# A change to a kernel

A Trainium2 kernel in raw Bass. Each change is traced through the code before it is run; then its result is given, and at the end why.

## The inputs

From the reference program:

~~~python
kernel_name = 'mk_vit_tower_postln_d4_tok_img768_r4_2fa9ba'
~~~

The reference program's inputs, by name, type and shape:

~~~text
x: float32 [64, 3, 96, 96]
L0_tok_W_proj: float32 [192, 768]
L0_tok_b_proj: float32 [192]
L0_attn_W_up: float32 [192, 576]
L0_attn_conv_w: float32 [288, 1, 4]
L0_attn_conv_b: float32 [288]
L0_attn_Wq: float32 [288, 288]
L0_attn_Wk: float32 [288, 288]
L0_attn_Wv: float32 [288, 288]
L0_attn_Wi: float32 [864, 8]
L0_attn_bi: float32 [8]
L0_attn_Wf: float32 [864, 8]
L0_attn_bf: float32 [8]
L0_attn_norm_w: float32 [288]
L0_attn_skip: float32 []
L0_attn_W_down: float32 [288, 192]
L0_ffn_w_in: float32 [1024, 192]
L0_ffn_g_in: float32 [192]
L0_ffn_w_out: float32 [192, 512]
L0_ffn_g_out: float32 [512]
L1_attn_w_qkv: float32 [576, 192]
L1_attn_b_qkv: float32 [576]
L1_attn_w_proj: float32 [192, 192]
L1_attn_b_proj: float32 [192]
L1_attn_projection: float32 [64, 16]
L1_ffn_ln1_g: float32 [192]
L1_ffn_ln1_b: float32 [192]
L1_ffn_qkv_w: float32 [192, 576]
L1_ffn_qkv_b: float32 [576]
L1_ffn_proj_w: float32 [192, 192]
L1_ffn_proj_b: float32 [192]
L1_ffn_ln2_g: float32 [192]
L1_ffn_ln2_b: float32 [192]
L1_ffn_gate_w: float32 [192, 8]
L1_ffn_w1: float32 [8, 192, 768]
L1_ffn_b1: float32 [8, 768]
L1_ffn_w2: float32 [8, 768, 192]
L1_ffn_b2: float32 [8, 192]
L2_attn_W_mem: float32 [192, 204]
L2_attn_conv_k: float32 [4, 1, 204]
L2_attn_W_q: float32 [192, 768]
L2_attn_theta_d_raw: float32 [1, 1, 12, 16, 4]
L2_attn_decay_slopes: float32 [12]
L2_attn_score_scale: float32 [12]
L2_attn_tanh_scale: float32 [12]
L2_attn_W_re: float32 [12, 16, 96]
L2_attn_W_im: float32 [12, 16, 96]
L2_attn_norm_scale: float32 [1, 1, 12, 16]
L2_attn_gate_W: float32 [192, 12]
L2_attn_gate_b: float32 [12]
L2_attn_skip_down_W: float32 [192, 48]
L2_attn_skip_up_W: float32 [48, 1152]
L2_attn_highway_scale: float32 [1, 1, 12, 1]
L2_attn_out_W: float32 [576, 192]
L2_ffn_gate_w: float32 [16, 192]
L2_ffn_shared_wg: float32 [2, 192, 768]
L2_ffn_shared_wu: float32 [2, 192, 768]
L2_ffn_shared_wd: float32 [2, 768, 192]
L2_ffn_wg: float32 [16, 192, 768]
L2_ffn_wu: float32 [16, 192, 768]
L2_ffn_wd: float32 [16, 768, 192]
L3_attn_w_in: float32 [576, 192]
L3_attn_w_out: float32 [192, 192]
L3_ffn_router_w: float32 [192, 8]
L3_ffn_wi: float32 [8, 192, 768]
L3_ffn_wo: float32 [8, 768, 192]
~~~

## The kernel

This version passes the check below. Parts that the changes do not touch are left out, as marked.

~~~python
from contextlib import ExitStack
import concourse.bass as bass
from concourse import mybir
F32 = mybir.dt.float32
BF16 = mybir.dt.bfloat16
ALU = mybir.AluOpType
ACT = mybir.ActivationFunctionType
AX = mybir.AxisListType.X
AXY = mybir.AxisListType.XY
D = 192
CH = 96
IMG = 36
T = 3 * IMG
NT = 22
G = 2
NP = NT // G
C = G * T
# ... lines 18 to 20 left out
BLOCK = 128
# ... lines 22 to 24 left out
class Lane:
# ... lines 26 to 31 left out
    def then(self, ins, sem=None):
        if sem is None:
# ... lines 34 to 43 left out
class Stage:
    def __init__(self, nc, name, cst):
        self.nc, self.name, self.ctx = nc, name, ExitStack()
        self.psum, self.bank, self.cst = cst.get("psum"), 0, cst
        self.own, self.before = [], cst.get("semaphores", [])
# ... lines 49 to 54 left out
    def sb(self, name, shape, dt=F32):
        return self.ctx.enter_context(self.nc.sbuf_tensor(f"{self.name}_{name}", shape, dt))
    def ps(self, shape):
        size = 1
        for n in shape[1:]:
            size *= n
        banks = self.psum[:, self.bank:self.bank + size // 512, :].rearrange("p a n -> p (a n)")
        self.bank += size // 512
        assert self.bank <= 8
        if len(shape) == 3:
            return banks.rearrange("p (a b) -> p a b", b=shape[2])
        return banks.rearrange("p (a b c) -> p a b c", b=shape[2], c=shape[3])
# ... lines 67 to 85 left out
        self.nc, self.ctx, self.cst = nc, ExitStack(), cst
        self.A, self.plans = A, plans
# ... lines 88 to 98 left out
    def sb(self, name, shape, dt=F32):
        return self.ctx.enter_context(self.nc.sbuf_tensor(f"ahead_{self.key}_{name}", shape, dt))
def bcast(ap, n):
    return bass.AP(tensor=ap.tensor, offset=ap.offset, ap=[[0, n]] + list(ap.ap))
def credit(eng, *sems):
    for s in sems:
        eng.sem_inc(s, 1)
def fetch(pool, h, hx, it, done, fetched):
    pool.wait_ge(done, it + 1)
    pool.tensor_copy(hx[:], h[:, bass.ds(it * G, G), :]).then_inc(fetched, 1)
def turn_pair(pe, out, hx, ident):
    for c in range(2):
        for u in range(G):
            last = pe.transpose(out[0:CH, c, u * T:(u + 1) * T], hx[:, u, c * CH:(c + 1) * CH], ident[0:T, 0:T])
    return last
# ... lines 114 to 119 stand in the diff
    then(dve.tensor_tensor(tmp, tmp, v, ALU.mult))
    then(dve.tensor_scalar(tmp, tmp, -0.5, 1.5, ALU.mult, ALU.add))
    then(dve.tensor_tensor(r, r, tmp, ALU.mult))
class Norm:
    def __init__(self, S, h, hx):
        self.h, self.hx, self.count = h, hx, NP + 1
        self.st = S.sb("nst", [T, NT, 6])
# ... lines 127 to 129 left out
    def add(self, L, y, x=None):
        dve = L.eng
        L.then(dve.tensor_tensor(self.h[:, bass.ds(L.it * G, G), :], (x or self.hx)[:], y, ALU.add))
        L.end()
        for u in range(G):
            t = bass.ds(L.it * G + u, 1)
            ins = dve.bn_stats(self.st[:, t, :].rearrange("p a n -> p (a n)"), self.h[:, t, :].rearrange("p a n -> p (a n)"))
        ins.then_inc(self.done, 1)
    def finish_vector(self, dve, eps=LN_EPS):
        dve.wait_ge(self.done, self.count)
        for t in range(NT):
            ins = dve.bn_aggr(self.mv[:, t, :], self.st[:, t, :])
# ... lines 142 to 153 left out
class TileLane(Lane):
    def __init__(self, eng, chain, it, u):
        self.eng, self.chain, self.n, self.it, self.u = eng, chain, 0, it, u
        self.now, self.last = eng.snap(it * G + u + 1), None
    def settle(self):
        if self.last:
            self.eng.wait_ge(*self.last)
            self.last = None
def step(lanes, make, sem=None, need=()):
    for L in lanes:
        L.need(*need)
        L.settle()
        ins = make(L.u)
        if sem is None:
# ... lines 168 to 170 left out
        else:
            ins.then_inc(sem, 1)
            L.last = (sem, L.now)
class TileNorm(Norm):
# ... lines 175 to 177 left out
    def add(self, L, y, x=None):
# ... lines 179 to 183 left out
        dve.bn_stats(self.st[:, t, :].rearrange("p a n -> p (a n)"), ht).then_inc(self.done, 1)
def fetch_tile(pool, h, hx, it, u, done, fetched):
    pool.wait_ge(done, it * G + u + 1)
    pool.tensor_copy(hx[:, u, :], h[:, bass.ds(it * G + u, 1), :].rearrange("p a n -> p (a n)")).then_inc(fetched, 1)
def fetch_tiles(pool, h, hx, read, fetched):
    for u in range(G):
        pool.tensor_copy(hx[:, u, :], h[:, u, :]).then_inc(fetched, 1)
    with pool.Fori(1, NP) as it:
        for u in range(G):
            for r in read:
                pool.wait_ge(r, it * G + (u + 1 - G))
            pool.tensor_copy(hx[:, u, :], h[:, bass.ds(it * G + u, 1), :].rearrange("p a n -> p (a n)")).then_inc(fetched, 1)
# ... lines 196 to 205 left out
        py = S.ps([128, 4, 512])
        s_w, s_x0, s_x1, s_y, s_h = S.sems("w", "x0", "x1", "y", "h")
# ... lines 208 to 236 left out
def weights_mlstm(S, A):
    NH, DH, INNER, MC = 8, 36, 288, 3
# ... lines 239 to 276 left out
def stage_mlstm(nc, A, h, cst):
    NH, DH, INNER, MC = 8, 36, 288, 3
    QS = DH ** -0.5
    ident, cmask = cst["ident"], cst["cmask"]
    with Stage(nc, "ml", cst) as S:
        (wup, wq, wk, wv, wqT, wkT, wvT, wgq, wgk, wgv, wd, cw, cb, nw, skip, bif, first0, firstneg, negsel) = cst["ahead"]["ml"]
        wg = S.sb("wg", [CH, 2, MC, 64])
        maskb = S.sb("maskb", [T, 4, T], BF16)
        identb = S.sb("identb", [T, T], BF16)
        hx = S.sb("hx", [T, G, D])
        hT = S.sb("hT", [CH, G, 2, T])
# ... lines 288 to 304 left out
        P0, P1, P2, P3 = [S.ps([128, G, 512]) for i in range(4)]
# ... lines 306 to 311 left out
        with nc.Block() as block:
# ... lines 313 to 415 left out
            def _(act):
                with act.Fori(0, NP) as it:
                    lanes = [TileLane(act, s_act[u], it, u) for u in range(G)]
                    for u, L in enumerate(lanes):
                        L.need(p_hT)
                        act.copy(hT[:, u], cut(P0, u, 2, T)).then_inc(c_hT, 1)
                    for u, L in enumerate(lanes):
                        L.need(p_xz)
                        act.copy(xm[:, u], cut(P1, u, MC, T)).then_inc(c_xm, 1)
                    for u, L in enumerate(lanes):
                        act.activation(sz[:, u], cut(P2, u, MC, T), ACT.Silu).then_inc(c_sz, 1)
                    for u, L in enumerate(lanes):
                        L.need(c_conv)
                        act.activation(xs[:, u], xc[:, u], ACT.Silu).then_inc(c_xs, 1)
# ... lines 430 to 435 left out
                    for u, L in enumerate(lanes):
                        L.need(p_qk)
                        act.copy(qT[:, u], cut(P0, u, 4, T, 128)).then_inc(c_q, 1)
# ... lines 439 to 457 left out
            def _(dve):
# ... lines 459 to 462 left out
                dve.tensor_copy(identb[:], ident[0:T, 0:T]).then_inc(s_m, 1)
                dve.wait_ge(p_wg, 1)
                dve.tensor_copy(wg[:].rearrange("p a m n -> p (a m n)"), P0[0:CH, 0, 0:2 * MC * 64]).then_inc(s_m, 1)
# ... lines 466 to 540 left out
def stage_bitffn(nc, A, h, cst):
    FF = 512
    BF = mybir.dt.bfloat16
    with Stage(nc, "bf", cst) as S:
        w1 = S.sb("w1", [CH, 2, 2 * FF])
# ... lines 546 to 554 left out
        hx = S.sb("hx", [T, G, D])
        xn = S.sb("xn", [T, G, D])
        xb = S.sb("xb", [T, G, D], BF)
        xT = S.sb("xT", [CH, G, 2, T], BF)
# ... lines 559 to 562 left out
        sg = S.sb("sg", [T, G, FF])
        sc = S.sb("sc", [T, 10, G])
        norm = TileNorm(S, h, hx)
        P0, P1, P2, P3 = [S.ps([128, 2, 512]) for i in range(4)]
# ... lines 567 to 570 left out
        with nc.Block() as block:
# ... lines 572 to 587 left out
            def _(pe):
# ... lines 589 to 591 left out
                pe.matmul(P0[:, 1, 0:1], ones[:], wsum[:, 1:2], start=True, stop=True).then_inc(w_sum, 1)
# ... lines 593 to 620 left out
            def _(act):
                with act.Fori(0, NP) as it:
                    lanes = [TileLane(act, None, it, u) for u in range(G)]
                    for u, L in enumerate(lanes):
                        L.need(s_hx)
                        act.activation(xn[:, u, :], hx[:, u, :], ACT.Square, accum_out=sc[:, 0, u:u + 1]).then_inc(q1_sum, 1)
# ... lines 627 to 629 left out
                    for u, L in enumerate(lanes):
                        L.need(p_xT)
                        act.copy(xT[:, u], P3[0:CH, u, 0:2 * T].rearrange("p (c n) -> p c n", c=2)).then_inc(c_xT, 1)
                    for u, L in enumerate(lanes):
                        L.need(p_h)
                        act.activation(sg[:, u, :], [P0, P1][u][0:T, 1, :], ACT.Silu, scale=sc[:, 2, u:u + 1]).then_inc(c_sg, 1)
# ... lines 636 to 654 left out
                then(dve.tensor_copy(idb[:], cst["ident"][0:T, 0:T]))
# ... lines 656 to 714 left out
def stage_performer(nc, A, h, cst):
    NH, DH, M, QG = 12, 16, 64, 4
    ident, same = cst["ident"], cst["same"]
    with Stage(nc, "pf", cst) as S:
        (wqk, bqk, wv, bv, wo, bo, proj) = cst["ahead"]["pf"]
        hx = S.sb("hx", [T, G, D])
        hb = S.sb("hb", [T, G, D])
        hT = S.sb("hT", [CH, G, 2, T])
# ... lines 723 to 728 left out
        on = S.sb("on", [T, G, D])
        oT = S.sb("oT", [CH, G, 2, T])
        norm = TileNorm(S, h, hx)
        P0, P1, P2, P3 = [S.ps([128, G, 512]) for i in range(4)]
# ... lines 733 to 743 left out
        with nc.Block() as block:
# ... lines 745 to 754 left out
            def _(pe):
# ... lines 756 to 770 left out
                with pe.Fori(0, NP) as it:
                    lanes = [TileLane(pe, None, it, u) for u in range(G)]
                    for u, L in enumerate(lanes):
                        L.need(s_hx)
                        turn_tile(pe, P3, hx, u, ident).then_inc(p_hT, 1)
# ... lines 776 to 802 left out
                    for u, L in enumerate(lanes):
                        L.need(c_on)
                        turn_tile(pe, P3, on, u, ident).then_inc(p_oT, 1)
# ... lines 806 to 811 left out
            def _(act):
                act.wait_ge(s_w, 1)
                with act.Fori(0, NP) as it:
                    lanes = [TileLane(act, s_act[u], it, u) for u in range(G)]
                    for u, L in enumerate(lanes):
                        L.need(p_hT)
                        act.copy(hT[:, u], cut(P3, u, 2, CH)).then_inc(c_hT, 1)
# ... lines 819 to 837 left out
            def _(dve):
# ... lines 839 to 841 left out
                with dve.Fori(0, NP) as it:
# ... lines 843 to 860 left out
                    for g in range(NG):
                        for u in range(G):
# ... lines 863 to 865 left out
                            dve.tensor_tensor(aa[:, u, g % 2], cut([P0, P1][g % 2], u, 3), same[:, 0:3, :], ALU.mult).then_inc(c_a, 1)
# ... lines 867 to 879 left out
        self.st = S.sb(name + "_st", [T, NT, 6])
# ... lines 881 to 883 left out
        ins = dve.bn_stats(self.st[:, t, :], self.src[:, t, :])
# ... lines 885 to 927 left out
def stage_attention(nc, A, h, cst):
    NH, DH = 12, 16
    ident, smask, side = cst["ident"], cst["smask"], cst["side"]
    NG = 4
    with Stage(nc, "at", cst) as S:
        (wqk, bqk, wv, bv, wo, bo, lg, lb) = cst["ahead"]["at"]
        mv = S.sb("mv", [T, NT, 2])
        hx = S.sb("hx", [T, G, D])
        hb = S.sb("hb", [T, G, D])
        xn = S.sb("xn", [T, G, D])
        hT = S.sb("hT", [CH, G, 2, T])
# ... lines 939 to 945 left out
        on = S.sb("on", [T, G, D])
        oT = S.sb("oT", [CH, G, 2, T])
        before = Moments(S, "before", h, mv)
        after = Moments(S, "after", side, cst["mv"])
        P0, P1, P2, P3 = [S.ps([128, G, 512]) for i in range(4)]
# ... lines 951 to 960 left out
        with nc.Block() as block:
# ... lines 962 to 973 left out
            def _(pe):
# ... lines 975 to 995 left out
                with pe.Fori(0, NP) as it:
                    lanes = [TileLane(pe, None, it, u) for u in range(G)]
                    for u, L in enumerate(lanes):
                        L.need(c_xn)
                        turn_tile(pe, P3, xn, u, ident).then_inc(p_hT, 1)
# ... lines 1001 to 1020 left out
                    for u, L in enumerate(lanes):
                        L.need(c_on)
                        turn_tile(pe, P3, on, u, ident).then_inc(p_oT, 1)
# ... lines 1024 to 1029 left out
            def _(act):
                act.wait_ge(s_w, 1)
                before.scalar(act)
                with act.Fori(0, NP) as it:
                    lanes = [TileLane(act, None, it, u) for u in range(G)]
                    for u, L in enumerate(lanes):
                        L.need(p_hT)
                        act.copy(hT[:, u], cut(P3, u, 2, CH)).then_inc(c_hT, 1)
# ... lines 1038 to 1043 left out
                    for g in range(NG + 1):
# ... lines 1045 to 1054 left out
                        for u in range(G):
                            if g:
# ... lines 1057 to 1059 left out
                                act.copy(pT[:, u], cut(P1, u, 3)).then_inc(c_t, 1)
# ... lines 1061 to 1065 left out
            def _(dve):
                dve.wait_ge(s_w, 1)
                before.vector(dve)
                with dve.Fori(0, NP) as it:
                    lanes = [TileLane(dve, s_dve[u], it, u) for u in range(G)]
                    for u, L in enumerate(lanes):
                        L.need(s_hx)
                        normed_tile(L, xn, hx, mv, lg, lb, c_xn)
                        dve.tensor_tensor(hb[:, u], hx[:, u], bo[:], ALU.add)
                    for u, L in enumerate(lanes):
                        L.need(p_qkv)
                        for m in range(3):
                            ins = dve.tensor_scalar(qk[:, u, m, :], cut(P0, u, 3, 128)[:, m, :], bqk[:, m:m + 1], None, ALU.add)
# ... lines 1079 to 1097 left out
                    for u, L in enumerate(lanes):
                        L.need(p_y)
                        dve.tensor_tensor(side[:, bass.ds(it * G + u, 1), :].rearrange("p a n -> p (a n)"), hb[:, u],
                                          P0[0:T, u, 0:D], ALU.add).then_inc(s_done, 1)
                dve.wait_ge(s_done, NT + 2)
                after.vector(dve)
def make_route(kind):
    E, TOP = {"gelu": (8, 2), "swiglu": (16, 2), "relu": (8, 1)}[kind]
    def stage_route(nc, A, h, cst):
# ... lines 1107 to 1116 stand in the diff
            sc = S.sb("sc", [T, 4, NT])
            ga = S.sb("ga", [T, NT, E])
            gb = S.sb("gb", [T, NT, E])
            if gelu:
                xn = S.sb("xn", [T, G, D])
                lg = S.sb("lg", [T, D])
                lb = S.sb("lb", [T, D])
                b2 = S.sb("b2", [8, D])
                gT = S.sb("gT", [8, 2, 4 * T])
            else:
                xn = hx
            P0, P1, P2, P3 = [S.ps([128, 2, 512]) for i in range(4)]
# ... lines 1129 to 1135 stand in the diff
            groups = [range(t, min(t + 4, NT)) for t in range(0, NT, 4)]
            def tile(x, it, u):
                return x[:, bass.ds(it * G + u, 1), :].rearrange("p a n -> p (a n)")
            with nc.Block() as block:
                @block.sync
                def _(sp):
                    S.clear_before(sp)
                    load(sp, s_w, loads)
# ... lines 1144 to 1146 left out
                def _(pool):
                    credit(pool, s_done)
                    credit(pool, s_done)
                    with pool.Fori(0, NP) as it:
                        for u in range(G):
                            fetch_tile(pool, side if gelu else h, hx, it, u, s_done, s_hx)
                @block.tensor
                def _(pe):
                    pe.wait_ge(s_w, 16 * len(loads))
                    with pe.Fori(0, NP) as it:
# ... lines 1157 to 1168 stand in the diff
                            if g >= 2:
                                pe.wait_ge(c_b, g - 1)
                            for i, t in enumerate(tiles):
                                ins = pe.transpose(P0[0:8, g % 2, i * T:(i + 1) * T], ga[:, t, :], ident[0:T, 0:T])
                            ins.then_inc(p_g, 1)
# ... lines 1174 to 1180 left out
                def _(act):
                    if kind == "swiglu":
                        with act.Fori(0, NP) as it:
                            for u in range(G):
                                act.wait_ge(c_T, it * G + u + 1)
                                act.copy(xT[:, :, bass.ds((it * G + u) * T, T)], hT[:, u]).then_inc(c_xT, 1)
                    act.wait_ge(c_d, 1)
                    if gelu:
                        act.activation(sc[:, 1, :], sc[:, 0, :], ACT.Exp).then_inc(c_e, 1)
                        for g, tiles in enumerate(groups):
# ... lines 1191 to 1193 left out
                            act.copy(gT[:, g % 2, 0:len(tiles) * T], P0[0:8, g % 2, 0:len(tiles) * T]).then_inc(c_gT, 1)
# ... lines 1195 to 1197 left out
                def _(dve):
                    dve.wait_ge(s_w, 16 * len(loads))
                    with dve.Fori(0, NP) as it:
                        lanes = [TileLane(dve, s_dve[u], it, u) for u in range(G)]
                        if gelu:
                            for u, L in enumerate(lanes):
                                L.need(s_hx)
                                normed_tile(L, xn, hx, mv, lg, lb, c_xn)
                                dve.tensor_copy(tile(side, it, u), xn[:, u])
                                L.end()
# ... lines 1208 to 1214 stand in the diff
                                L.need(c_xT)
                            dve.tensor_copy(tile(lo, it, u), P1[0:T, u, 0:E]).then_inc(s_done, 1)
                    dve.wait_ge(s_done, NT + 2)
                    K = Chain(dve, v)
                    def wide(x):
# ... lines 1220 to 1262 left out
    E, top = {"gelu": (8, 2), "swiglu": (16, 2), "relu": (8, 1)}[kind]
# ... lines 1264 to 1271 left out
def make_dispatch(kind):
    E, TOP = {"gelu": (8, 2), "swiglu": (16, 2), "relu": (8, 1)}[kind]
    NB = block_count(kind)
    def stage_dispatch(nc, A, h, cst):
        picks, slots, owner = cst["picks"], cst["slots"], cst["owner"]
        rows = cst["side"] if kind == "gelu" else h
        with Stage(nc, "dp_" + kind, cst) as S:
            iota = S.sb("iota", [T, 16])
            before = S.sb("before", [T, T])
# ... lines 1281 to 1284 left out
            base = S.sb("base", [T, NT + 1, E])
# ... lines 1286 to 1292 left out
            loads = [(iota[:], A["iota"][:, 0]), (before[:], A["before"]), (ones[:], A["ones"][0:T, 0:T]),
                     (blocks[:], A["blocks"][:, :, 0:E])]
            with nc.Block() as block:
# ... lines 1296 to 1300 left out
                def _(dve):
                    V = Chain(dve, v)
                    dve.wait_ge(s_w, 16 * len(loads))
# ... lines 1304 to 1335 left out
                def _(pe):
                    pe.wait_ge(s_w, 16 * len(loads))
# ... lines 1338 to 1355 left out
            s_add, s_shared = S.sems("add", "shared")
# ... lines 1357 to 1376 left out
                        dve.tensor_tensor(h[:], h[:], cst["side"][:], ALU.add).then_inc(s_shared, 1)
# ... lines 1378 to 1390 left out
DEEP = 3
def down_width(kind):
    return 6 * D + (6 if kind == "gelu" else 0)
def make_resident(kind):
    E = {"gelu": 8, "swiglu": 16, "relu": 8}[kind]
# ... lines 1396 to 1399 left out
def make_blocks(kind):
    NB = block_count(kind)
    HID, KC = 768, 6
    glu = kind == "swiglu"
    PARTS_UP = 2 if glu else 1
    UP = HID * PARTS_UP
    E = {"gelu": 8, "swiglu": 16, "relu": 8}[kind]
# ... lines 1407 to 1412 left out
    def stage_blocks(nc, A, h, cst):
        ident, owner = cst["ident"], cst["owner"]
        w2all = cst["ahead"]["w2" + kind]
        with Stage(nc, "bl_" + kind, cst) as S:
            w1 = S.sb("w1", [128, DEEP, UP + UP // 2])
# ... lines 1418 to 1420 left out
            hid = S.sb("hid", [128, 2, KC, BLOCK])
            sg = S.sb("sg", [128, 2, 3, BLOCK])
            y = S.sb("y", [128, 2, D])
            banks = [S.ps([128, 2, 512]) for j in range(2)]
            dn = S.ps([128, 2, 512])
            tp = S.ps([128, 2, 512])
            s_w = S.sems(*(f"w1{i}" for i in range(DEEP)))
            s_x = S.sems(*(f"x{i}" for i in range(DEEP)))
            s_st = S.sems("st0", "st1")
            s_all, s_w2, p_T, c_T, s_up, s_silu, s_hid, s_dn, c_y = S.sems(*"all w2 p_T c_T up silu hid dn c_y".split())
# ... lines 1431 to 1436 left out
            with nc.Block() as block:
                @block.sync
                def _(sp):
                    def fetch_block(n):
                        if n >= DEEP:
                            sp.wait_ge(p_T, n - DEEP + 1)
                        sp.dma_start(xr[:, n % DEEP], cst["xs"][n * BLOCK:(n + 1) * BLOCK]).then_inc(s_x[n % DEEP], 16)
                        e = bass.ds(sp.value_load(owner[0:1, n:n + 1], min_val=0, max_val=E - 1), 1)
                        if n >= DEEP:
                            sp.wait_ge(s_up, HALF * (n - DEEP + 1))
                        sp.dma_start(w1[:, n % DEEP], A[kind + "_w1"][e].rearrange("e p n -> (e p) n")).then_inc(s_w[n % DEEP], 16)
# ... lines 1448 to 1461 left out
                def _(pool):
                    pool.wait_ge(s_all, 1)
                    for n in range(NB):
                        e = bass.ds(pool.value_load(owner[0:1, n:n + 1], min_val=0, max_val=E - 1), 1)
                        if n >= DEEP:
                            pool.wait_ge(s_dn, n - DEEP + 1)
                        pool.tensor_copy(w2[:, n % DEEP], w2all[:, e, :].rearrange("p e n -> p (e n)")).then_inc(s_w2, 1)
                @block.tensor
                def _(pe):
                    def turn(n):
                        pe.wait_ge(s_x[n % DEEP], arrivals(n))
                        if n >= 2:
                            pe.wait_ge(c_T, n - 1)
                        x = xr[:, n % DEEP]
                        pe.transpose(tp[:, n % 2, 0:BLOCK], x[:, 0:128], ident[:])
                        pe.transpose(tp[:, n % 2, BLOCK:2 * BLOCK], x[:, 64:192], ident[:]).then_inc(p_T, 1)
                    def rise(n):
                        pe.wait_ge(s_w[n % DEEP], arrivals(n))
                        pe.wait_ge(c_T, n + 1)
                        w = w1[:, n % DEEP]
                        for j in range(HALF):
                            if glu and n:
                                pe.wait_ge(s_hid, (n - 1) * 2 + j + 1)
                            if not glu and n >= 2:
                                pe.wait_ge(s_hid, n - 1)
                            for i, pair in enumerate(tiles_of_half(j)):
                                for side, (part, m) in enumerate(pair):
                                    o = part * HID + m * 128
                                    pe.matmul(up_tile(n, j, i, side), w[:, o:o + 128], xt[:, n % 2, side, :], start=True, stop=False)
                                o = UP + (3 * j + i) * 128
                                for side in range(2):
                                    r = slice(64 - 64 * side, 128 - 64 * side)
                                    ins = pe.matmul(up_tile(n, j, i, side), w[r, o:o + 128], xt[r, n % 2, 1 - side, :], start=False, stop=True)
                            ins.then_inc(s_up, 1)
                    def fall(n):
                        pe.wait_ge(s_w2, n + 1)
                        pe.wait_ge(s_hid, HALF * (n + 1))
                        if n >= 2:
                            pe.wait_ge(c_y, n - 1)
                        for k in range(KC):
                            ins = pe.matmul(dn[:, n % 2, 0:D], hid[:, n % 2, k, :], w2[:, n % DEEP, k * D:(k + 1) * D],
                                            start=(k == 0), stop=(k == KC - 1))
                        ins.then_inc(s_dn, 1)
# ... lines 1505 to 1514 left out
                def _(act):
                    for n in range(NB):
                        if kind == "gelu":
                            act.wait_ge(s_w2, n + 1)
                        for j in range(HALF):
                            act.wait_ge(s_up, HALF * n + j + 1)
                            if glu:
                                if n:
                                    act.wait_ge(s_hid, (n - 1) * 2 + j + 1)
                                act.activation(sg[:, j], bank_pair(n, j)[:, 0, 0:3 * BLOCK].rearrange("p (i n) -> p i n", i=3),
                                               ACT.Silu).then_inc(s_silu, 1)
                                continue
                            if n >= 2:
                                act.wait_ge(s_dn, n - 1)
                            if kind == "relu":
                                for side in range(2):
                                    ins = act.activation(hid[:, n % 2, side:KC:2, :],
                                                         bank_pair(n, j)[:, side, 0:3 * BLOCK].rearrange("p (i n) -> p i n", i=3), ACT.Relu)
                            else:
                                for i, pair in enumerate(tiles_of_half(j)):
                                    for side, (_, m) in enumerate(pair):
                                        ins = act.activation(hid[:, n % 2, m, :], up_tile(n, j, i, side), ACT.Gelu,
                                                             bias=w2[:, n % DEEP, 6 * D + m:6 * D + m + 1])
                            ins.then_inc(s_hid, 1)
                @block.vector
                def _(dve):
                    def turned(n):
                        dve.wait_ge(p_T, n + 1)
                        if n >= 2:
                            dve.wait_ge(s_up, HALF * (n - 1))
                        dve.tensor_copy(xt[:, n % 2].rearrange("p k n -> p (k n)"), tp[:, n % 2, 0:2 * BLOCK]).then_inc(c_T, 1)
                    def multiply(n):
                        if not glu:
                            return
                        for j in range(2):
                            dve.wait_ge(s_silu, n * 2 + j + 1)
                            if n >= 2:
                                dve.wait_ge(s_dn, n - 1)
                            dve.tensor_tensor(hid[:, n % 2, 3 * j:3 * j + 3, :], sg[:, j],
                                              bank_pair(n, j)[:, 1, 0:3 * BLOCK].rearrange("p (i n) -> p i n", i=3), ALU.mult).then_inc(s_hid, 1)
                    def lay(n):
                        dve.wait_ge(s_dn, n + 1)
                        if n >= 2:
                            dve.wait_ge(s_st[n % 2], 16 * (n // 2))
                        dve.tensor_copy(y[:, n % 2], dn[:, n % 2, 0:D]).then_inc(c_y, 1)
                    turned(0)
                    turned(1)
                    multiply(0)
                    for n in range(NB):
                        if n + 2 < NB:
                            turned(n + 2)
                        if n + 1 < NB:
                            multiply(n + 1)
                        lay(n)
    return stage_blocks
def stage_shared(nc, A, h, cst):
    HID, KC = 768, 6
# ... lines 1572 to 1582 stand in the diff
        with nc.Block() as block:
# ... lines 1584 to 1592 stand in the diff
            def _(pool):
# ... lines 1594 to 1668 stand in the diff
    def then(self, ins):
        self.n += 1
        ins.then_inc(self.sem, 1)
        self.eng.wait_ge(self.sem, self.n)
def weights_spectral(S, A):
    NH, DH, M, NM, KQ = 12, 16, 4, 204, 6
# ... lines 1675 to 1680 left out
    wg = S.sb("wg", [CH, 2, NH])
# ... lines 1682 to 1694 left out
    bufs = (wm, ck, wq, wg, wsd, wsu, hws, wbd, wo, tri, ta, slope, dist, ssc, tsc, nsc, gbi)
    return bufs, [
        (wm[:], A["sp_wm"].rearrange("(k p) n -> p k n", p=CH)), (ck[:], bcast(A["sp_ck"], CH)),
        (wq[:], A["sp_wq"].rearrange("(k p) n -> p k n", p=CH)),
        (wg[:], A["sp_wg"].rearrange("(k p) n -> p k n", p=CH)),
# ... lines 1700 to 1707 left out
def stage_spectral(nc, A, h, cst):
# ... lines 1709 to 1712 left out
    ident = cst["ident"]
    with Stage(nc, "sp", cst) as S:
        (wm, ck, wq, wg, wsd, wsu, hws, wbd, wo, tri, ta, slope, dist, ssc, tsc, nsc, gbi) = cst["ahead"]["sp"]
# ... lines 1716 to 1720 left out
        hx = S.sb("hx", [T, G, D])
# ... lines 1722 to 1962 left out
def stage_quantised(nc, A, h, cst):
    NH, DH, TT = 12, 16, NT * T
    BF = mybir.dt.bfloat16
    RMAX = bass.bass_isa.ReduceOp.max
    ident, side = cst["ident"], cst["side"]
    with Stage(nc, "qa", cst) as S:
# ... lines 1969 to 1975 left out
        E = S.sb("E", [T, NT, 432])
        vb = S.sb("vb", [T, NT, D], BF)
        hx = S.sb("hx", [T, G, D])
        hT = S.sb("hT", [CH, G, 2, T])
# ... lines 1980 to 2012 left out
        with nc.Block() as block:
# ... lines 2014 to 2021 left out
            def _(pool):
                def maximum(n, first, count):
                    pool.wait_ge(s_max, n + 1)
                    pool.partition_all_reduce(gm[:, first:first + count], pm[:, first:first + count], 128, RMAX).then_inc(s_gp, 1)
# ... lines 2026 to 2042 left out
            def _(pe):
                pe.wait_ge(s_w, 16 * 4)
                pe.wait_ge(s_ready, READY_W)
                with pe.Fori(0, NP) as it:
                    lanes = [TileLane(pe, None, it, u) for u in range(G)]
                    for u, L in enumerate(lanes):
                        L.need(s_hx)
                        turn_tile(pe, PD, hx, u, ident).then_inc(p_hT, 1)
# ... lines 2051 to 2113 left out
            def _(act):
                with act.Fori(0, NP) as it:
                    lanes = [TileLane(act, None, it, u) for u in range(G)]
                    for u, L in enumerate(lanes):
                        L.need(p_hT)
                        act.copy(hT[:, u], cut(PD, u, 2, CH)).then_inc(c_hT, 1)
# ... lines 2120 to 2315 left out
def run_part(nc, A, h, cst, part):
    ahead, stages = part
# ... lines 2318 to 2323 left out
def tower(nc, A, out, h_in=None):
    cst = {}
    with Stage(nc, "tower", cst) as S:
        cst["semaphores"] = []
        h = S.sb("h", [T, NT, D])
        cst |= {"ident": S.sb("ident", [128, 128]), "cmask": S.sb("cmask", [T, 4, T]), "same": S.sb("same", [T, 4, T]),
               "smask": S.sb("smask", [T, 4, T])}
        loaded = ["ident", "cmask", "same", "smask"]
        cst["psum"] = S.ctx.enter_context(nc.psum_tensor("psum", [128, 8, 512], F32))
        cst["side"] = S.sb("side", [T, NT, D])
        cst["xs"] = nc.dram_tensor("rows_in", (MAXB * BLOCK, D), F32, kind="Internal").ap()
        cst["ys"] = nc.dram_tensor("rows_out", (MAXB * BLOCK, D), F32, kind="Internal").ap()
# ... lines 2336 to 2342 stand in the diff
        zeros = S.sb("zeros", [128, D])
        cst["sent"], cst["sent_count"] = S.sem("sent"), 0
        cst["came"], cst["came_count"] = S.sem("came"), 0
        cst["got"] = S.sems(*(f"got{i}" for i in range(WAY)))
        cst["semaphores"] = []
        with nc.Block() as block:
# ... lines 2349 to 2352 left out
            def _(sp):
# ... lines 2354 to 2357 left out
                if h_in is not None:
# ... lines 2359 to 2361 left out
        for part in PARTS:
            run_part(nc, A, h, cst, part)
# ... lines 2364 to 2368 left out
def tiles_of(tokens):
    import numpy as np
    t = np.asarray(tokens).reshape(64 * IMG, -1)
    return np.concatenate([t[:21 * T].reshape(21, T, -1), t[None, 61 * IMG:64 * IMG]])
def spread(w, axis, width, to):
    import numpy as np
    w = np.moveaxis(np.asarray(w), axis, -1)
    g = w.reshape(w.shape[:-1] + (-1, width))
    out = np.zeros(g.shape[:-1] + (to,), np.float32)
    out[..., :width] = g
    return np.moveaxis(out.reshape(w.shape[:-1] + (-1,)), -1, axis)
def layout(I):
    import numpy as np
    A = {}
    p = np.asarray(I["x"]).reshape(64, 3, 6, 16, 6, 16).transpose(0, 2, 4, 1, 3, 5).reshape(64 * IMG, 768)
    A["xT"] = tiles_of(p).reshape(NT * T, 768).T
# ... lines 2385 to 2388 left out
    same = n[:, None] // IMG == n[None, :] // IMG
# ... lines 2390 to 2399 left out
    A["ml_wqT"], A["ml_wkT"], A["ml_wvT"] = A["ml_wq"].T, A["ml_wk"].T, np.asarray(A["ml_wv"]).T
# ... lines 2401 to 2407 left out
    A["ml_cw"] = np.asarray(I["L0_attn_conv_w"]).reshape(288, 4)
    A["ml_cb"] = np.asarray(I["L0_attn_conv_b"]).reshape(3, CH).T
    A["ml_nw"] = np.asarray(I["L0_attn_norm_w"]).reshape(3, CH).T
    A["ml_skip"] = np.asarray(I["L0_attn_skip"]).reshape(1)
# ... lines 2412 to 2416 left out
    w, b = np.asarray(I["L1_attn_w_qkv"]).T, np.asarray(I["L1_attn_b_qkv"])
    A["pf_wqk"] = spread(w[:, 0:384], 1, 16, 32)
    A["pf_bqk"] = spread(b[0:384], 0, 16, 32).reshape(6, 128).T
# ... lines 2420 to 2426 left out
    w, b = np.asarray(I["L1_ffn_qkv_w"]), np.asarray(I["L1_ffn_qkv_b"])
    A["at_wqk"] = spread(w[:, 0:384], 1, 16, 32)
    A["at_bqk"] = spread(b[0:384], 0, 16, 32).reshape(6, 128).T
    A["at_wv"], A["at_bv"] = w[:, 384:], b[384:]
    A["at_wo"], A["at_bo"] = I["L1_ffn_proj_w"], I["L1_ffn_proj_b"]
# ... lines 2432 to 2440 stand in the diff
    def packed(*parts):
        parts = [np.asarray(p) for p in parts]
        if len(parts) == 2:
            sides = [p.reshape(len(p), D, 6, 128) for p in parts]
            top = np.concatenate([parts[0][:, 0:128], parts[1][:, 64:192]], 2)
        else:
            tiles = parts[0].reshape(len(parts[0]), D, 6, 128)
            sides = [tiles[:, :, 0::2], tiles[:, :, 1::2]]
            top = np.stack([sides[0][:, 0:128], sides[1][:, 64:192]], 3).reshape(len(tiles), 128, -1)
        tail = np.concatenate([s[:, r].reshape(len(s), 64, -1) for s, r in zip(sides[::-1], (slice(0, 64), slice(128, 192)))], 1)
        return np.concatenate([top, tail], 2)
    A["gelu_w1"] = packed(I["L1_ffn_w1"])
# ... lines 2453 to 2459 stand in the diff
    A["sp_wq"] = np.asarray(I["L2_attn_W_q"]).reshape(D, 384, 2).transpose(0, 2, 1).reshape(D, 768)
    A["sp_wg"], A["sp_gb"] = I["L2_attn_gate_W"], I["L2_attn_gate_b"]
    A["sp_wsd"], A["sp_wsu"] = I["L2_attn_skip_down_W"], I["L2_attn_skip_up_W"]
    A["sp_hw"] = np.asarray(I["L2_attn_highway_scale"]).reshape(12)
    bd = np.zeros((3, 128, 384), np.float32)
# ... lines 2465 to 2472 left out
    A["sp_theta"] = np.asarray(I["L2_attn_theta_d_raw"]).reshape(768)
# ... lines 2474 to 2476 left out
    A["sp_ns"] = np.asarray(I["L2_attn_norm_scale"]).reshape(D)
    w = np.asarray(I["L3_attn_w_in"]).T
    A["qa_wi"] = np.concatenate([spread(w[:, 0:384], 1, 16, 32), w[:, 384:]], 1)
    A["qa_wo"] = np.asarray(I["L3_attn_w_out"]).T
# ... lines 2481 to 2483 left out
def kernel(**inputs):
# ... lines 2485 to 2489 left out
    A = {k: nc.dram_tensor("in_" + k, v.shape, F32, kind="ExternalInput").ap() for k, v in arrays.items()}
# ... lines 2491 to 2493 left out
    o = np.asarray(r.results[0]["out"])
    return np.concatenate([o[:21].reshape(63 * IMG, D), o[21, 2 * IMG:]]).reshape(64, IMG, D)
~~~

## The check

Each version is built for the chip and then run in the instruction-level simulator with its race detector on. The run must end, and the outputs must be finite and agree with the reference within bounds. A version can fail by a data race, a semaphore race, a deadlock, NaN or inf, wrong values, a read of memory that it has not written, or a refusal by the build. The simulator fills memory that was never written with NaN and refuses most reads of bytes that still belong to an earlier tile.

## Change 1, to the kernel above

~~~diff
--- before.py
+++ after.py
@@ -114,6 +114,10 @@
 def turn_tile(pe, out, hx, u, ident):
     for c in range(2):
         last = pe.transpose(out[0:CH, u, c * T:(c + 1) * T], hx[:, u, c * CH:(c + 1) * CH], ident[0:T, 0:T])
+    return last
+def turn_lapped(pe, out, hx, u, ident):
+    for c in range(2):
+        last = pe.transpose(out[:, u, c * T:(c + 1) * T], hx[:, u, 64 * c:64 * c + 128], ident[0:T, 0:T])
     return last
 def polish(dve, then, r, v, tmp):
     then(dve.tensor_tensor(tmp, r, r, ALU.mult))
@@ -1107,10 +1111,10 @@
         ident, side, mv, picks, gates, xT = [cst[k] for k in ("ident", "side", "mv", "picks", "gates", "xT")]
         gelu = kind == "gelu"
         with Stage(nc, "rt_" + kind, cst) as S:
-            wg = S.sb("wg", [CH, 2, E])
+            wg = S.sb("wg", [128, 2, E])
             iota = S.sb("iota", [T, 16])
             hx = S.sb("hx", [T, G, D])
-            hT = S.sb("hT", [CH, G, 2, T])
+            hT = S.sb("hT", [128, G, 2, T])
             lo = S.sb("lo", [T, NT, E])
             top = S.sb("top", [T, NT, 8])
             idx = S.sb("idx", [T, NT, 8], mybir.dt.uint32)
@@ -1129,7 +1133,7 @@
             (s_w, s_hx, s_done, c_xn, p_T, c_T, c_xT, p_l, v, c_d, c_e, c_g, p_g, c_gT, p_b, c_b) = S.sems(
                 *"w hx done c_xn p_T c_T c_xT p_l v c_d c_e c_g p_g c_gT p_b c_b".split())
             s_dve = S.sems("dve0", "dve1")
-            loads = [(wg[:], A[kind + "_gate"].rearrange("(k p) n -> p k n", p=CH)),
+            loads = [(wg[:, 0], A[kind + "_gate"][0:128]), (wg[64:128, 1], A[kind + "_gate"][128:D]),
                      (iota[:], A["iota"][:, 0])]
             if gelu:
                 loads += [(lg[:], bcast(A["gelu_g"], T)), (lb[:], bcast(A["gelu_b"], T)), (b2[:], A["gelu_b2"])]
@@ -1157,12 +1161,11 @@
                         lanes = [TileLane(pe, None, it, u) for u in range(G)]
                         for u, L in enumerate(lanes):
                             L.need(c_xn if gelu else s_hx)
-                            turn_tile(pe, P0, xn, u, ident).then_inc(p_T, 1)
+                            turn_lapped(pe, P0, xn, u, ident).then_inc(p_T, 1)
                         for u, L in enumerate(lanes):
                             L.need(c_T)
-                            for k in range(2):
-                                ins = pe.matmul(P1[0:T, u, 0:E], hT[:, u, k, :], wg[:, k, :], start=(k == 0), stop=(k == 1))
-                            ins.then_inc(p_l, 1)
+                            pe.matmul(P1[0:T, u, 0:E], hT[:, u, 0, :], wg[:, 0, :], start=True, stop=False)
+                            pe.matmul(P1[0:T, u, 0:E], hT[64:128, u, 1, :], wg[64:128, 1, :], start=False, stop=True).then_inc(p_l, 1)
                     if gelu:
                         pe.wait_ge(c_g, 1)
                         for g, tiles in enumerate(groups):
@@ -1208,7 +1211,7 @@
                                 dve.tensor_tensor(tile(h, it, u), tile(h, it, u), hx[:, u], ALU.add)
                         for u, L in enumerate(lanes):
                             L.need(p_T)
-                            dve.tensor_copy(hT[:, u], P0[0:CH, u, 0:2 * T].rearrange("p (k n) -> p k n", k=2)).then_inc(c_T, 1)
+                            dve.tensor_copy(hT[:, u], P0[:, u, 0:2 * T].rearrange("p (k n) -> p k n", k=2)).then_inc(c_T, 1)
                         for u, L in enumerate(lanes):
                             L.need(p_l)
                             if kind == "swiglu":
@@ -1572,11 +1575,11 @@
     N = 2
     xT, side = cst["xT"], cst["side"]
     with Stage(nc, "shared", cst) as S:
-        w1 = [S.sb(f"w1{x}", [CH, 2, 2 * HID]) for x in range(N)]
+        w1 = [S.sb(f"w1{x}", [128, 3 * HID]) for x in range(N)]
         w2 = [S.sb(f"w2{x}", [128, KC, D]) for x in range(N)]
         hid = S.sb("hid", [128, 2, KC, C])
-        sg = S.sb("sg", [128, 2, 3, C])
-        up = [S.ps([128, 6, 256]) for j in range(2)]
+        sg = S.sb("sg", [128, 3, 2, C])
+        up = [S.ps([128, 4, 256]) for j in range(3)]
         dn = S.ps([128, 2, 2, 256])
         s_w = S.sems("w0", "w1")
         s_up, s_silu, s_hid, s_dn, s_acc = S.sems("up", "silu", "hid", "dn", "acc")
@@ -1584,9 +1587,8 @@
             @block.sync
             def _(sp):
                 S.clear_before(sp)
-                credit(sp, s_hid, s_dn, s_acc)
                 for x in range(N):
-                    sp.dma_start(w1[x][:].rearrange("p k n -> p (k n)"), A["shared_w1"][x]).then_inc(s_w[x], 16)
+                    sp.dma_start(w1[x][:], A["shared_w1"][x]).then_inc(s_w[x], 16)
                     sp.dma_start(w2[x][:].rearrange("p k n -> p (k n)"), A["shared_w2"][x]).then_inc(s_w[x], 16)
                 S.load_ahead(sp)
             @block.gpsimd
@@ -1594,75 +1596,71 @@
                 send_rows(pool, cst, h, 2)
             @block.tensor
             def _(pe):
-                def rise(n, p, x, cols):
-                    for j in range(2):
-                        pe.wait_ge(s_hid, n * 2 + 1 if p is None else n * 2 + j)
-                        for i in range(3):
+                def rise(n):
+                    x, cols = n // NP, slice(n % NP * C, n % NP * C + C)
+                    w = w1[x]
+                    pe.wait_ge(s_w[x], 32)
+                    for j in range(3):
+                        if n:
+                            pe.wait_ge(s_hid, (n - 1) * 3 + j + 1)
+                        for i in range(2):
+                            m = (2 * j + i) * 128
                             for part in range(2):
-                                o = part * HID + (3 * j + i) * 128
-                                for k in range(2):
-                                    ins = pe.matmul(up[j][:, part * 3 + i, 0:C], w1[x][:, k, o:o + 128],
-                                                    xT[:, k, cols], start=(k == 0), stop=(k == 1))
+                                o = part * HID + m
+                                pe.matmul(up[j][:, part * 2 + i, 0:C], w[:, o:o + 128], xT[:, part, cols], start=True, stop=False)
+                            for part in range(2):
+                                r = slice(64 - 64 * part, 128 - 64 * part)
+                                ins = pe.matmul(up[j][:, part * 2 + i, 0:C], w[r, 2 * HID + m:2 * HID + m + 128],
+                                                xT[r, 1 - part, cols], start=False, stop=True)
                         ins.then_inc(s_up, 1)
-                def fall(n, b, x, first=False):
-                    pe.wait_ge(s_hid, n * 2 + 3)
-                    pe.wait_ge(s_acc, n + 1 if first else n)
+                def fall(n):
+                    x, b = n // NP, n % 2
+                    pe.wait_ge(s_hid, n * 3 + 3)
+                    if n >= 2:
+                        pe.wait_ge(s_acc, n - 1)
                     for u in range(G):
                         for k in range(KC):
                             ins = pe.matmul(dn[0:T, b, u, 0:D], hid[:, b, k, u * T:(u + 1) * T], w2[x][:, k, :],
                                             start=(k == 0), stop=(k == KC - 1))
                     ins.then_inc(s_dn, 1)
-                for x in range(N):
-                    base = x * NP
-                    pe.wait_ge(s_w[x], 32)
-                    rise(base, None, x, slice(0, C))
-                    with pe.Fori(0, NP // 2) as q:
-                        n = pe.snap(q * 2 + base)
-                        rise(n + 1, 1, x, bass.ds(q * (2 * C) + C, C))
-                        fall(n, 0, x, True)
-                        rise(n + 2, 1, x, bass.ds(q * (2 * C) + 2 * C, C))
-                        fall(n + 1, 1, x)
-                    fall(base + NP - 1, 0, x)
+                rise(0)
+                for n in range(N * NP):
+                    if n + 1 < N * NP:
+                        rise(n + 1)
+                    fall(n)
             @block.scalar
             def _(act):
-                def bend(n, first=False):
-                    for j in range(2):
-                        act.wait_ge(s_up, n * 2 + j + 1)
-                        act.wait_ge(s_hid, n * 2 + (1 if first else j))
-                        act.activation(sg[:, j], up[j][:, 0:3, 0:C], ACT.Silu).then_inc(s_silu, 1)
-                for x in range(N):
-                    bend(x * NP, True)
-                    with act.Fori(0, NP // 2) as q:
-                        n = act.snap(q * 2 + x * NP)
-                        bend(n + 1, True)
-                        bend(n + 2)
+                for n in range(N * NP):
+                    for j in range(3):
+                        act.wait_ge(s_up, n * 3 + j + 1)
+                        if n:
+                            act.wait_ge(s_hid, (n - 1) * 3 + j + 1)
+                        act.activation(sg[:, j], up[j][:, 0:2, 0:C], ACT.Silu).then_inc(s_silu, 1)
             @block.vector
             def _(dve):
-                def multiply(n, b, first=False):
-                    for j in range(2):
-                        dve.wait_ge(s_silu, n * 2 + j + 1)
-                        dve.wait_ge(s_dn, n + 1 if first else n)
-                        dve.tensor_tensor(hid[:, b, 3 * j:3 * j + 3, :], sg[:, j], up[j][:, 3:6, 0:C], ALU.mult).then_inc(s_hid, 1)
-                def gather(n, b, pair, x):
-                    dve.wait_ge(s_dn, n + 2)
-                    dve.wait_ge(s_acc, n + 1)
+                def multiply(n):
+                    for j in range(3):
+                        dve.wait_ge(s_silu, n * 3 + j + 1)
+                        if n >= 2:
+                            dve.wait_ge(s_dn, n - 1)
+                        dve.tensor_tensor(hid[:, n % 2, 2 * j:2 * j + 2, :], sg[:, j], up[j][:, 2:4, 0:C], ALU.mult).then_inc(s_hid, 1)
+                def gather(n):
+                    x, pair = n // NP, n % NP
+                    dve.wait_ge(s_dn, n + 1)
+                    if n:
+                        dve.wait_ge(s_acc, n)
                     for u in range(G):
-                        st = side[:, bass.ds(pair * G + u, 1), :].rearrange("p a n -> p (a n)")
+                        st = side[:, pair * G + u, :]
                         if x == 0:
-                            ins = dve.tensor_scalar(st, dn[0:T, b, u, 0:D], 1.0 / N, None, ALU.mult)
+                            ins = dve.tensor_scalar(st, dn[0:T, n % 2, u, 0:D], 1.0 / N, None, ALU.mult)
                         else:
-                            ins = dve.scalar_tensor_tensor(st, dn[0:T, b, u, 0:D], 1.0 / N, st, ALU.mult, ALU.add)
+                            ins = dve.scalar_tensor_tensor(st, dn[0:T, n % 2, u, 0:D], 1.0 / N, st, ALU.mult, ALU.add)
                     ins.then_inc(s_acc, 1)
-                for x in range(N):
-                    base = x * NP
-                    multiply(base, 0, True)
-                    with dve.Fori(0, NP // 2) as q:
-                        n = dve.snap(q * 2 + base)
-                        multiply(n + 1, 1, True)
-                        gather(n, 0, q * 2, x)
-                        multiply(n + 2, 0)
-                        gather(n + 1, 1, q * 2 + 1, x)
-                    gather(base + NP - 1, 0, NP - 1, x)
+                multiply(0)
+                for n in range(N * NP):
+                    if n + 1 < N * NP:
+                        multiply(n + 1)
+                    gather(n)
 class Chain:
     def __init__(self, eng, sem, n=0):
         self.eng, self.sem, self.n = eng, sem, n
@@ -2336,7 +2334,7 @@
         cst["slots"] = S.sb("slots", [T, 2, NT], mybir.dt.uint32)
         cst["owner"] = S.sb("owner", [1, MAXB], mybir.dt.int32)
         cst["picks"] = S.sb("picks", [T, NT, 2])
-        cst["xT"] = S.sb("xT", [CH, 2, NT * T])
+        cst["xT"] = S.sb("xT", [128, 2, NT * T])
         cst["gates"] = S.sb("gates", [T, NT, 2])
         cst["mv"] = S.sb("mv", [T, NT, 2])
         s_c, s_z, s_clean, s_out = S.sems("const", "zeros", "clean", "out")
@@ -2432,9 +2430,6 @@
     A["at_g"], A["at_b"] = I["L1_ffn_ln1_g"], I["L1_ffn_ln1_b"]
     A["gelu_g"], A["gelu_b"], A["gelu_b2"] = I["L1_ffn_ln2_g"], I["L1_ffn_ln2_b"], I["L1_ffn_b2"]
     A["gelu_gate"] = I["L1_ffn_gate_w"]
-    def up(*parts):
-        w = np.concatenate([np.asarray(p) for p in parts], 2)
-        return w.reshape(len(w), 2, CH, -1).transpose(0, 2, 1, 3).reshape(len(w), CH, -1)
     def down(w):
         w = np.asarray(w)
         return w.reshape(len(w), 6, 128, D).transpose(0, 2, 1, 3).reshape(len(w), 128, -1)
@@ -2453,7 +2448,7 @@
     A["gelu_w2"] = np.concatenate([down(I["L1_ffn_w2"]), np.asarray(I["L1_ffn_b1"]).reshape(8, 6, 128).transpose(0, 2, 1)], 2)
     A["swiglu_gate"] = I["L2_ffn_gate_w"].T
     A["swiglu_w1"], A["swiglu_w2"] = packed(I["L2_ffn_wg"], I["L2_ffn_wu"]), down(I["L2_ffn_wd"])
-    A["shared_w1"], A["shared_w2"] = up(I["L2_ffn_shared_wg"], I["L2_ffn_shared_wu"]), down(I["L2_ffn_shared_wd"])
+    A["shared_w1"], A["shared_w2"] = packed(I["L2_ffn_shared_wg"], I["L2_ffn_shared_wu"]), down(I["L2_ffn_shared_wd"])
     A["relu_gate"] = I["L3_ffn_router_w"]
     A["relu_w1"], A["relu_w2"] = packed(I["L3_ffn_wi"]), down(I["L3_ffn_wo"])
     A["sp_wm"], A["sp_ck"] = I["L2_attn_W_mem"], np.asarray(I["L2_attn_conv_k"]).reshape(4, 204)
~~~

### Trace

1. The hunks in order.
   - A new helper `turn_lapped` transposes columns 0:128 and 64:192 of a tile into all 128 partitions.
   - Route stage: `wg` and `hT` grow from 96 to 128 partitions.
   - Route `loads`: one gate DMA becomes two, on s_w.
   - Route PE: the lapped transpose goes into P0. The two logit matmuls into P1 have K=128 and K=64.
   - Route DVE: the copy P0 to hT covers 128 partitions.
   - Shared stage buffers: `w1` becomes [128, 2304], `sg` [128, 3, 2, C], and `up` three [128, 4, 256] tensors.
   - Shared SP: the credits to s_hid, s_dn and s_acc go.
   - Shared PE, ACT and DVE: dynamic loops become unrolled ones over n = 0..21, with three parts j each.
   - `cst["xT"]` grows to 128 partitions.
   - `layout`: `up()` is removed and `shared_w1` comes from `packed`.

2. Lapped layout. For c=0 partition p holds feature p. For c=1, `hx[:, u, 64:192]` puts feature 64+p on partition p. The output `out[:, u, c*T:(c+1)*T]` is [128,108] in bank u of P0, columns 0:108 and 108:216. The input is [108,128] and the identity [108,108], so the shapes agree. The copy `hT[:, u] <- P0[:, u, 0:2*T]` reads 128 partitions × 216 columns, all written by the two transposes. p_T is attached to the second, and the Trainium skill's TensorE page says MATMULs complete in program order.

3. Logits. The first matmul pairs `hT[:, u, 0, :]` (features 0..127) with `wg[:, 0, :]` (gate rows 0..127). The second pairs `hT[64:128, u, 1, :]` (features 128..191) with `wg[64:128, 1, :]`, loaded from `A[...][128:D]`, 64 rows. That makes 192 features, each once. Is `wg[0:64, 1]`, which no DMA writes, read? Both printed readers avoid it. Both operands start at partition 64, a legal row position. start=True and then start=False write the same columns of bank u of P1, with no other matmul between them.

4. Load count. For relu and swiglu `len(loads)` is now 3, and PE and DVE wait for `16 * len(loads)` = 48. For gelu the list has 6 entries and the wait is 96. The wait is the full total, so a partial completion cannot meet it, provided `load` (body left out) handles the list as before; it receives only pairs of equal shapes, [128,E] and [64,E].

5. xT. ACT does `act.copy(xT[:, :, ds(...,T)], hT[:, u])`: [128,2,108] on both sides. Over 22 tiles it fills all 2376 columns of both planes on all 128 partitions. Can DVE overwrite hT before ACT has read it? `L.need(c_xT)` precedes the `lo` copy of the same trip, and the next hT write is in the following trip. This closes. Bytes per partition of xT do not change.

6. Weights in `packed`, two parts. `top` joins wg rows 0..127 and wu rows 64..191, so its width is 1536. `tail` zips sides reversed with (0:64, 128:192): partitions 0..63 hold wu rows 0..63, and partitions 64..127 hold wg rows 128..191, width 768. The total of 2304 equals `3 * HID`, and the DMA shape [128,2304] matches `w1[x][:]`.
   For part 0, the full matmul uses wg 0..127 with xT plane 0. Then r=64:128 takes wg 128..191 with `xT[64:128, 1]`, features 128..191.
   For part 1, the full matmul uses wu 64..191 with plane 1. Then r=0:64 takes wu 0..63 with `xT[0:64, 0]`.
   The offset o = part*768 + m with m = (2j+i)*128 ends at 1536, and the tail offset 1536+m ends at 2304. Both are right.

7. PSUM size and bits. Each `up[j]` has 1024 fp32, two banks. Three take banks 0..5 and `dn` takes 6 and 7: 8 in all, which meets the assert. Slot `part*2+i` places part 0 in the first bank of up[j] and part 1 in the second. Does a start=True clear an open group? For i=0 the order is part 0 start, part 1 start, part 0 finish, part 1 finish, and the starts are in different banks. i=1 starts only after both have finished. In `dn[b]` the u=0 group is complete before u=1 starts. The PSUM page says `first_mm` clears bits, not data, so finished slots stay.

8. Row tiles. The PSUM page warns of two TensorE writes from different row tiles into one bank. The 64-row matmuls with r=64:128 only write the part 0 bank, and those with r=0:64 only the part 1 bank. The full-height matmuls occupy every row. The two half tiles therefore never share a bank. In the route there is only the 64:128 half.

9. PE against ACT and DVE on `up` and `sg`. At n=0 rise waits on no s_hid. At n=1, j=0 it waits for s_hid 1, which is multiply(0,0). That multiply followed s_silu 1, so both readers of up[0] are done. At n=21, j=2 it waits for 20*3+3 = 63, multiply(20,2). ACT writes `sg[:, j]` under the same threshold, so the previous reader has finished. Do ACT and DVE meet in a bank? ACT reads slots 0:2, the first bank, and DVE slots 2:4, the second. No.

10. `hid` and `dn`. fall(n) waits for s_hid 3n+3: 3, 33 at n=10, 66 at n=21. DVE supplies 22*3 = 66. multiply(n) overwrites hid[n%2] after s_dn >= n-1, hence after fall(n-2). At n=2 that is 1. fall(n) overwrites dn[n%2] after s_acc >= n-1, which is gather(n-2). gather(n) waits for s_dn n+1, at most 22. hid slots 2j:2j+2 cover k=0..5 in the order of m, matching w2 from `down`.

11. Side accumulation. gather(11) has x=1, pair=0 and reads side tiles 0 and 1 written by gather(0). `wait_ge(s_acc, 11)` covers that same-engine read, which program order alone would not make safe. Each increment sits on the u=1 instruction; could the u=0 write be unfinished? The PSUM page gives VectorE's queue as strict FIFO, and it is an earlier instruction of the same length. The next reader of u=0 is eleven gathers later. For x=1, `st` as in and out is elementwise at the same addresses.

12. Removed credits. Formerly each of the three semaphores got one extra increment. Does any new threshold still count it? Thresholds at n=0 and n=1 are skipped or real: multiply(1) has no s_dn wait, and fall(0) and fall(1) have no s_acc wait. None is one too high. s_w[x] waits for 32 from two DMAs of 16, the full total.

13. Deadlock. PE runs rise 0, rise 1, fall 0, rise 2, fall 1. DVE runs multiply 0, multiply 1, gather 0, multiply 2. rise 1 needs multiply(0,j), which needs only rise 0 and ACT. fall 0 needs s_hid 3. multiply 2 needs fall 0 and rise 2, and rise 2 needs multiply 1. fall 2 needs gather 0, which DVE issues before multiply 2. At the end, fall 21 needs s_acc 20 (gather 19) and s_hid 66, and gather 21 follows it. At n=11 `pe.wait_ge(s_w[1], 32)` precedes use of w1[1], and fall(11) comes later still. No cycle appears.

14. Remaining items. cols reach 10*216+216 = 2376, the width of xT. Each w1 buffer falls from 12288 to 9216 bytes per partition, and sg stays at 5184. `up()` has no printed caller left. Whether a left-out line uses `cst["xT"]` or `up()` cannot be settled; outside the route and the shared stage nothing printed does.

15. Weighing. No printed line gives a fault. The riskiest new access is the split contraction on partition halves, `w[r, 2*HID+m...]` with `xT[r, 1 - part, cols]`. The `tail` line in `packed`, with reversed sides and slices 0:64 and 128:192, closes it. The unrolled reuse of `up[j]` is closed by `pe.wait_ge(s_hid, (n - 1) * 3 + j + 1)`. The forecast is that the version passes.

Verdict before the run: it passes the check (chance of passing: 90 in 100).

### Result

The version passed the check. It also gave the right result on a Trainium2 chip.

## Why change 1 passed

A near version failed with a data race:

~~~text
PsumBankConflict: PSUM bank conflict (core 0): PE WRITE(psum) and the earlier PE WRITE(psum) both use PSUM bank 1, partitions 0-31, and nothing orders them: the earlier instruction is PE instruction #6817 and engine PE is only synchronized with PE instructions through #6813. PSUM collision: two Tensor Engine matmuls from different row tiles (stationary operands at SBUF partitions 0 and 64, tiling mode 64x128) write the same PSUM bank quadrant (partitions 0-127 and 0-127) without ordering. The PE array runs different row tiles of one tiling mode concurrently; on trn2 this is NRT error 1004 (PSUM_COLLISION) at 4 or more fp32 columns per matmul and silently wrong sums at 1-2 columns.
[cut]
~~~

From that version to this one (the hunks that bear on the fault; one other is left out):

~~~diff
--- before.py
+++ after.py
@@ -1579,6 +1579,6 @@
         w2 = [S.sb(f"w2{x}", [128, KC, D]) for x in range(N)]
         hid = S.sb("hid", [128, 2, KC, C])
-        sg = S.sb("sg", [128, 2, 3, C])
-        up = [S.ps([128, 6, 256]) for j in range(2)]
+        sg = S.sb("sg", [128, 3, 2, C])
+        up = [S.ps([128, 4, 256]) for j in range(3)]
         dn = S.ps([128, 2, 2, 256])
         s_w = S.sems("w0", "w1")
@@ -1601,20 +1601,20 @@
                     w = w1[x]
                     pe.wait_ge(s_w[x], 32)
-                    for j in range(2):
+                    for j in range(3):
                         if n:
-                            pe.wait_ge(s_hid, (n - 1) * 2 + j + 1)
-                        for i in range(3):
-                            m = (3 * j + i) * 128
+                            pe.wait_ge(s_hid, (n - 1) * 3 + j + 1)
+                        for i in range(2):
+                            m = (2 * j + i) * 128
                             for part in range(2):
                                 o = part * HID + m
-                                pe.matmul(up[j][:, part * 3 + i, 0:C], w[:, o:o + 128], xT[:, part, cols], start=True, stop=False)
+                                pe.matmul(up[j][:, part * 2 + i, 0:C], w[:, o:o + 128], xT[:, part, cols], start=True, stop=False)
                             for part in range(2):
                                 r = slice(64 - 64 * part, 128 - 64 * part)
-                                ins = pe.matmul(up[j][:, part * 3 + i, 0:C], w[r, 2 * HID + m:2 * HID + m + 128],
+                                ins = pe.matmul(up[j][:, part * 2 + i, 0:C], w[r, 2 * HID + m:2 * HID + m + 128],
                                                 xT[r, 1 - part, cols], start=False, stop=True)
                         ins.then_inc(s_up, 1)
                 def fall(n):
                     x, b = n // NP, n % 2
-                    pe.wait_ge(s_hid, n * 2 + 2)
+                    pe.wait_ge(s_hid, n * 3 + 3)
                     if n >= 2:
                         pe.wait_ge(s_acc, n - 1)
~~~

The place most easily broken is the split contraction. The finishing matmuls use `w[r, ...]` with r = 64:128 for part 0 and 0:64 for part 1, which are different row tiles. The rule comes from the message and from the PSUM page of the Trainium skill: such writes may not reach one bank × quadrant unordered, and the PE queue's order is not enough.

In the near version `up[j]` was `[128, 6, 256]`, three banks of two 256-column slots, with slot `part * 3 + i`. Part 0 took slots 0 to 2 and part 1 slots 3 to 5. The middle bank therefore held slot 2 (part 0, i=2, stationary rows from 64) and slot 3 (part 1, i=0, rows from 0). No semaphore wait stood between those two writes. The message reports row tiles at partitions 0 and 64 in PSUM bank 1 with nothing ordering them. It numbers the earlier write (#6817) and the last PE instruction that PE is synchronized with (#6813), but names no slots, so slots 3 and 2 of `up[0]` are the likely pair.

`up = [S.ps([128, 4, 256]) for j in range(3)]` with `up[j][:, part * 2 + i, 0:C]` removes the overlap. Slots 0 and 1 fill the first bank with part 0, slots 2 and 3 the second with part 1. Each bank then receives only one kind of half tile. Six `up` banks and two of `dn` make exactly 8.

The trace in hindsight. The forecast was right. Step 8 decided it, with the slot-to-bank map of step 7; the near version's message confirms that rule.

Step 11 is false in part: "The next reader of u=0 is eleven gathers later". That holds for gathers 0 to 10 only. For gathers 11 to 21 the next printed reader of those `side` tiles is `dve.tensor_tensor(h[:], h[:], cst["side"][:], ALU.add)` in a later stage.

The pass settles, for the simulator, the doubts about `load` in step 4 and about left-out users of `cst["xT"]` and `up()` in step 14. The chip result is a separate run and was also right.

To carry over. When a contraction is split into matmuls whose stationary operands start at different partitions, map every output slot to its PSUM bank over all loop indices. Check that no bank quadrant receives two different row tiles of one tiling mode without a wait or an explicit drain between them.
